# A change to a kernel

A Trainium2 kernel in raw Bass. Each change is traced through the code before it is run; then its result is given, and at the end why.

## The inputs

From the reference program:

~~~python
kernel_name = 'mk_perceiver_d1_seqx_r4_e1e522'
~~~

The reference program's inputs, by name, type and shape:

~~~text
x: float32 [64, 64, 256]
ctx_768: float32 [64, 256, 192]
L0_xattn_Wv: float32 [128, 256]
L0_xattn_bv: float32 [128]
L0_xattn_Wt: float32 [128, 192]
L0_xattn_bt: float32 [128]
L0_attn_wq: float32 [256, 256]
L0_attn_bq: float32 [256]
L0_attn_wk: float32 [256, 256]
L0_attn_bk: float32 [256]
L0_attn_wv: float32 [256, 256]
L0_attn_bv: float32 [256]
L0_attn_wo: float32 [256, 256]
L0_attn_bo: float32 [256]
L0_ffn_router_w: float32 [256, 14]
L0_ffn_w1: float32 [14, 256, 512]
L0_ffn_b1: float32 [14, 512]
L0_ffn_w2: float32 [14, 512, 256]
L0_ffn_b2: float32 [14, 256]
~~~

## The kernel

This version passes the check below. Parts that the changes do not touch are left out, as marked.

~~~python
from contextlib import ExitStack
import numpy as np
import concourse.bass as bass
from concourse import mybir
F32 = mybir.dt.float32
BF16 = mybir.dt.bfloat16
U32 = mybir.dt.uint32
I32 = mybir.dt.int32
ALU = mybir.AluOpType
ACT = mybir.ActivationFunctionType
AX = mybir.AxisListType
P = 128
B, S, D = 64, 64, 256
SC, DC, H = 256, 192, 128
NH, HD = 16, 16
E, F = 14, 512
NTOK = B * S
NT = NTOK // P
CB = DC - P
NB = NT // 2
# ... lines 21 to 23 left out
HC = P // HD
NPAIR = NH // 2
RG = P // 2
HG = RG // HD
VW = 2 * (HD + 1)
W2N = 16
W2C = E * FC * D // W2N
NSLOT = NTOK // P + E - 1
EVEN = -(-(NTOK // P + E // 2) // 4) * 4
REGION = NTOK + P
PAD0 = 8
REC = 264
R_RSTD, R_MEAN, R_VAR, R_PROB, R_TOK = D, D + 1, D + 2, D + 3, D + 4
NOWHERE = 1 << 20
# ... lines 38 to 43 stand in the diff
TURN = 4
GROUP = 4
DX = D + E
HEADT = 24
HEAD = -(-(HEADT * P - E * (P - 1)) // P)
LOOSE = 7
RECS = 8
LOG_SCALE = 2.0 ** -10
def need(engine, semaphore, value, most=None):
    if isinstance(value, int):
        if value <= 0:
            return
        if most is not None:
            value = min(value, most)
    engine.wait_ge(semaphore, value)
def run_steps(engine, step, first, last, lo=LO, hi=HI, turn=TURN):
    for i in range(first, lo):
        step(i, i % turn)
    with engine.Fori(0, (hi - lo) // turn) as n:
        for k in range(turn):
            step(n * turn + (lo + k), (lo + k) % turn)
    for i in range(hi, last):
        step(i, i % turn)
def live(t):
    return not isinstance(t, int) or 0 <= t < NT
def paired(t):
    return not isinstance(t, int) or 0 <= t < NB
# ... lines 71 to 78 left out
def arrivals(t, slot, ring, each):
    if isinstance(t, int):
        return each * (t // ring + 1)
    return (t - slot) * (each // ring) + each
# ... lines 83 to 86 left out
def build(nc, x, xT, ctxT, wvT, wtT, xb, wqT, wkT, avT, woT, bq, bk, bv, bo, boc, woN, routerT, w1, w2, b1T, b2, out):
    routed = nc.dram_tensor("routed", ((E + 1) * REGION, REC), F32).ap()
    deviations = nc.dram_tensor("deviations", (NB, P, 2), F32).ap()
    ctx = ExitStack()
    with ctx:
        def sb(name, shape, dtype=F32):
            return ctx.enter_context(nc.sbuf_tensor(name, shape, dtype))
        def sem(name):
            return ctx.enter_context(nc.semaphore(name))
# ... lines 96 to 105 left out
        def rows(t):
            return tok[:, bass.ds(t * D, D)]
# ... lines 108 to 145 left out
        std_b = arena[:, 2048:2048 + 4 * P].rearrange("p (s j) -> p s j", s=2)
        wvc_s = arena[:, 2048 + 4 * P:2048 + 4 * P + KC * H].rearrange("p (c h) -> p c h", c=KC)
        pair_rstd, pair_rvar, pair_std = (arena[:, 3072 + n * NT:3072 + (n + 1) * NT] for n in range(3))
# ... lines 149 to 153 left out
        vd = arena[:, 8192:8192 + 4 * NPAIR * VW].rearrange("p (s b n j) -> p s b n j", s=2, b=2, n=NPAIR)
# ... lines 155 to 162 left out
        pair_mv = sb("pair_mv", [P, 2, 2, 2])
        pair_vareps = sb("pair_vareps", [P, 2, 2])
        open_rstd = sb("open_rstd", [P, 2, 2])
        vnorm = sb("vnorm", [P, 2, 2])
        xn = sb("xn", [P, 2, D])
        xnT = sb("xnT", [P, 2, D])
        stats = sb("stats", [P, 2, 6])
        mv = sb("mv", [P, 2, 2, 2])
        mean = sb("mean", [P, NT])
        vareps = sb("vareps", [P, NT])
        rstd = sb("rstd", [P, NT])
# ... lines 174 to 180 stand in the diff
        smax = sb("smax", [P, NH])
        rsum = sb("rsum", [P, NH])
        o_n = sb("o_n", [P, D])
        ov = sb("ov", [P, D])
        dot = sb("dot", [P, NH])
        coef = sb("coef", [P, NH])
        along = sb("along", [P, D])
        o_f = sb("o_f", [P, 2, D])
        oT = sb("oT", [P, 2, D])
        stats3 = sb("stats3", [P, 6])
# ... lines 191 to 227 left out
        psum = ctx.enter_context(nc.psum_tensor("psum", [P, 8 * 512], F32))
        def bank(n, width=512):
            return psum[:, n * 512:n * 512 + width]
        fold = bank(1)[:, 400:400 + 4 * E].rearrange("p (n e) -> p n e", e=E)
        def turn_bank(t):
            return bank(5 if isinstance(t, int) and t < 2 else 1, D)
        def hid_bank(p):
            return bank(4 * (1 - p))
        def t_bank(p, b):
            return bank(4 + 2 * p + b)
# ... lines 238 to 244 stand in the diff
        y_out = [sem(f"y_out{n}") for n in range(4)]
        names = """
            first_made
            mask_made wv_in wt_in xb_in ctx_head_in consts_in zeroed consts_made vd_ones w2_in b2_in pads_out
            a_stats_raw a_stats a_vareps a_rstd a_std std_out a_xn a_xT_psum a_xT t_psum t_sbuf v_psum v_sbuf vsq_ok vnorm_unit
            vnorm_psum vnorm_sbuf dots_psum norms_kept norms_log norms_inv cos_sbuf tok_sum
            stats_raw stats_ok vareps_ok rstd_ok xn_ok xT_psum xT_ok qk_psum k_ok q_ok
            val_psum val_ok vv_ok vvsum_raw rvv_raw rvv_ok vd_ok kd_ok s_psum smax_ok centred exp_ok pT_psum pT_ok
            o_psum rsum_ok on_ok ov_ok dot_ok coef_ok along_ok of_ok oT_psum oT_ok wo_psum x3_ok
            bo_added stats3_raw stats3_ok vareps3_ok rstd3_ok std_ok l1_ok logit_ok
# ... lines 255 to 260 left out
        s = {n: sem(n) for n in names}
        block = ctx.enter_context(nc.Block())
        @block.sync
        def _(sp):
            rest = [(wq_s[:, :, :], wqT), (wk_s[:, :, :], wkT), (av_s[:, :, 0:D], avT), (wo_s[:, :, 0:D], woT),
                    (rt_s[:, :, :], routerT), (bq_s[:, :], bq), (bk_s[:, :], bk), (b1_s[:, :], b1T),
                    (woN_s[:, :, :], woN), (boc_s[:, :], boc),
                    (bv_s[:, :], bv.broadcast_to([P, D])), (bo_s[:, :], bo.broadcast_to([P, D]))]
            def load_x(i, k):
                need(sp, x_in[k], arrivals(i - 4, k, 4, 16))
                sp.dma_start(tok[:, bass.ds(i * 2 * D, 2 * D)].rearrange("p (j d) -> p j d", j=2),
                             x[bass.ds(i * 2 * P, 2 * P), :].rearrange("(j p) d -> p j d", j=2)).then_inc(x_in[k], 16)
            def load_tokens(i, k):
                if isinstance(i, int) and i == 6:
                    for to, source in rest:
                        sp.dma_start(to, source).then_inc(s["consts_in"], 16)
                if isinstance(i, int) and i == 0:
                    load_x(0, 0)
                    sp.dma_start(ctx_in_sb[:, 0, 0:2 * SC], ctxT[0, :, 0:2 * SC]).then_inc(s["ctx_head_in"], 16)
                    load_x(1, 1)
                    sp.dma_start(ctx_in_sb[:, 0, 2 * SC:CW], ctxT[0, :, 2 * SC:CW]).then_inc(ctx_in[0], 16)
                else:
                    need(sp, s["t_psum"], i - 3)
                    if not isinstance(i, int) or i >= TURNED:
                        sp.dma_start(xT_s[:, k], xT[bass.ds(i, 1)].rearrange("o p j -> (o p) j")).then_inc(ctx_in[k], 16)
                    sp.dma_start(ctx_in_sb[:, k], ctxT[bass.ds(i, 1)].rearrange("o p j -> (o p) j"))\
# ... lines 287 to 293 stand in the diff
            sp.wait_ge(s["zeroed"], ZEROED)
            def attention_moves(i, k):
                p = k % 2
                if isinstance(i, int) and i == LO - 1:
                    sp.wait_ge(s["cos_sbuf"], NB)
                if live(i):
                    need(sp, s["s_psum"], i - 1)
                if isinstance(i, int) and i >= LO + W2N:
                    sp.wait_ge(s["x3_ok"], E)
                    for e in range(2 * (i - LO - W2N), min(2 * (i - LO - W2N) + 2, E)):
                        sp.dma_start(b2_s[:, e * D:(e + 1) * D], b2[e:e + 1, :].broadcast_to([P, D]))\
                            .then_inc(s["b2_in"], 16)
# ... lines 306 to 317 stand in the diff
                    for r in range(RING):
                        sp.wait_ge(rec_out[r], arrivals(NT - RING + r, r, RING, 16))
                e = sp.value_load(expert_tab[0:1, bass.ds(i, 1)], min_val=0, max_val=E - 1)
                at = sp.value_load(base_tab[0:1, bass.ds(i, 1)], min_val=0, max_val=E * REGION)
                def load_record():
                    need(sp, s["g_y"], i - RECS + 1)
                    need(sp, s["g_token"], i - RECS + 1)
                    sp.dma_start(slot_rec[:, k, :], routed[bass.ds(at, P), :]).then_inc(rec_in[k], 16)
                def load_w1():
                    need(sp, s["g_hT_psum"], i - 3)
                    sp.dma_start(w1_s[:, k % 4, :], w1[bass.ds(e, 1)].rearrange("o p j -> (o p) j"))\
# ... lines 329 to 335 left out
                if isinstance(i, int) and i == part[1] - 1:
                    for t in range(i - 3, i + 1):
                        sp.wait_ge(y_out[t % 4], arrivals(t, t % 4, 4, 16))
            run_steps(sp, attention_moves, 0, NT - 1, LO, LO + W2N)
            sp.wait_ge(s["head_ok"], 2)
            sp.wait_ge(s["pads_out"], 16)
            for r in range(RING):
                sp.wait_ge(rec_out[r], arrivals(HEADT - RING + r, r, RING, 16))
            load_slot(0, 0, (0, EVEN))
            attention_moves(NT - 1, (NT - 1) % TURN)
            run_slots(sp, load_slot, 0, 0, used_tab, 1)
        @block.gpsimd
        def _(pool):
# ... lines 349 to 353 left out
            for tile, value in ((pair_rstd, LOG_SCALE ** 0.5), (pair_rvar, LOG_SCALE)):
                pool.memset(tile[:, 0:2 * TURNED], value).then_inc(s["vnorm_unit"], 1)
            def later_consts(i):
                if 4 <= i < 6:
                    half = 2 * NPAIR * VW
# ... lines 359 to 367 left out
                elif i == 2:
                    pool.memset(head_of[:, :, :], 1.0).then_inc(s["mask_made"], 1)
                    pool.wait_ge(s["mask_made"], 1)
                    pool.affine_select(out=head_of[:, :, :], in_=head_of[:, :, :], compare_op=ALU.is_gt, fill=0.0, base=1,
                                       pattern=[[-HD, HG], [-RG, 2]], channel_multiplier=1).then_inc(s["mask_made"], 1)
                    pool.wait_ge(s["mask_made"], 2)
                    pool.affine_select(out=head_of[:, :, :], in_=head_of[:, :, :], compare_op=ALU.is_gt, fill=0.0, base=HD,
                                       pattern=[[HD, HG], [RG, 2]], channel_multiplier=-1).then_inc(s["mask_made"], 1)
# ... lines 376 to 386 left out
            def context_step(j, k):
                p, q = k % 2, k % 2
                def deviation(n, p):
                    pair = bass.ds(n * 2, 2)
                    need(pool, s["a_stats"], n + 1)
                    need(pool, s["a_rstd"], n - 1)
                    need(pool, s["a_std"], n - TURNED - 1)
                    pool.tensor_scalar(pair_vareps[:, p], pair_mv[:, p, :, 1], LN_EPS, 1.0 / LOG_SCALE, ALU.add, ALU.mult)\
                        .then_inc(s["a_vareps"], 1)
                    need(pool, s["a_vareps"], n + 1)
                    pool.tensor_tensor(pair_rstd[:, pair], pair_vareps[:, p], mhalf[:, :].broadcast_to([P, 2]), ALU.pow)\
                        .then_inc(s["a_rstd"], 1)
                    need(pool, s["a_rstd"], n + 1)
                    pool.tensor_tensor(pair_rvar[:, pair], pair_rstd[:, pair], pair_rstd[:, pair], ALU.mult)
                    pool.tensor_tensor(pair_std[:, pair], pair_vareps[:, p], pair_rstd[:, pair], ALU.mult)\
                        .then_inc(s["a_std"], 1)
                n = j + TURNED
                if isinstance(j, int) and 0 <= n < TURNED:
                    need(pool, s["a_stats"], n + 1)
                    pool.tensor_tensor(pair_vareps[:, p], pair_mv[:, p, :, 1], eps[:, :].broadcast_to([P, 2]), ALU.add)\
                        .then_inc(s["a_vareps"], 1)
                    need(pool, s["a_vareps"], n + 1)
# ... lines 409 to 416 stand in the diff
                    need(pool, s["stats_ok"], b + 1)
                    pool.tensor_tensor(vareps[:, pair], mv[:, 1 - p, :, 1], eps[:, :].broadcast_to([P, 2]), ALU.add)\
                        .then_inc(s["vareps_ok"], 1)
                    pool.tensor_copy(mean[:, pair], mv[:, 1 - p, :, 0])
                    need(pool, s["vareps_ok"], b + 1)
                    pool.tensor_tensor(rstd[:, pair], vareps[:, pair], mhalf[:, :].broadcast_to([P, 2]), ALU.pow)\
                        .then_inc(s["rstd_ok"], 1)
                    need(pool, s["rstd_ok"], b + 1)
                    pool.tensor_tensor(std[:, pair], vareps[:, pair], rstd[:, pair], ALU.mult).then_inc(s["std_ok"], 1)
                if paired(j):
# ... lines 427 to 432 stand in the diff
                y, w, x = i - 3, i - 4, i - 9
                sent = [x] if live(x) else []
                if isinstance(i, int) and i >= HEADT + 5:
                    sent = [x for x in (2 * i - 38, 2 * i - 37) if x < HEADT]
                def settled(x, r):
                    grouped = x + GROUP - r % GROUP
                    need(pool, s["pos_ok"], grouped)
                    need(pool, s["prob_ok"], grouped)
                    need(pool, s["token_ok"], grouped)
                    need(pool, s["rstd3_ok"], grouped)
                def send(x, r):
                    if isinstance(x, int):
                        settled(x, r)
                    pool.indirect_dma_start(out=routed, out_offset=bass.IndirectOffsetOnAxis(ap=pos[:, r, :], axis=0),
# ... lines 447 to 449 left out
                if live(y):
                    need(pool, s["on_ok"], y + 1)
                    pool.tensor_tensor(ov[:, :], o_n[:, :], v_s[:, (k - 3) % 4, :], ALU.mult).then_inc(s["ov_ok"], 1)
                if live(y):
                    need(pool, s["coef_ok"], y + 1)
                    v_y = v_s[:, (k - 3) % 4, :].rearrange("p (h d) -> p h d", h=NH)
                    pool.tensor_tensor(along[:, :].rearrange("p (h d) -> p h d", h=NH), v_y,
                                       coef[:, :].unsqueeze(2).broadcast_to([P, NH, HD]), ALU.mult)\
                        .then_inc(s["along_ok"], 1)
                if live(w) and k % GROUP == GROUP - 1:
                    r = slice((k - 7) % RING, (k - 7) % RING + GROUP)
                    need(pool, s["stats3_ok"], w + 1)
                    pool.tensor_tensor(vareps3[:, :], rec[:, r, R_VAR], eps[:, :].broadcast_to([P, GROUP]), ALU.add)\
                        .then_inc(s["vareps3_ok"], GROUP)
                    pool.tensor_copy(rec[:, r, R_TOK].bitcast(U32), token_ids[:, bass.ds(w - 3, GROUP)])\
                        .then_inc(s["token_ok"], GROUP)
                    need(pool, s["vareps3_ok"], w + 1)
                    pool.tensor_tensor(rec[:, r, R_RSTD], vareps3[:, :], mhalf[:, :].broadcast_to([P, GROUP]), ALU.pow)\
                        .then_inc(s["rstd3_ok"], GROUP)
                if live(i):
                    need(pool, s["xn_ok"], i + 1)
# ... lines 471 to 473 left out
                if live(i):
                    need(pool, s["val_ok"], i + 1)
                    need(pool, s["vvsum_raw"], i)
                    pool.tensor_tensor(vv[:, :], v_s[:, k % 4, :], v_s[:, k % 4, :], ALU.mult).then_inc(s["vv_ok"], 1)
                return send
            run_steps(pool, context_step, -4, NB - 1, 6, 10)
# ... lines 480 to 482 left out
            context_step(NB - 1, NB - 1)
            attention_step(1, 1)
            context_step(NB, NB)
            run_steps(pool, attention_step, 2, NT + 2, RLO, RHI, RING)
            def expert_step(i, k, part):
# ... lines 488 to 491 left out
                if within(t, part):
                    need(pool, rec_in[n], arrivals(t, n, RECS, 16))
                    if not isinstance(t, int) or t >= 4:
                        need(pool, y_out[r], arrivals(t - 4, r, 4, 16))
# ... lines 496 to 499 left out
                if isinstance(i, int) and i == HEAD:
                    for n in range(HEAD - 3, HEAD):
                        pool.wait_ge(y_out[n % 4], arrivals(n, n % 4, 4, 16))
                pool.indirect_dma_start(
                    out=out, out_offset=bass.IndirectOffsetOnAxis(ap=token_of[:, q, :], axis=0),
# ... lines 505 to 523 left out
        def _(dve):
            dve.wait_ge(s["first_made"], 5)
            def ones_of_values():
                dve.wait_ge(s["zeroed"], ZEROED)
                for q in range(2):
                    for b in range(2):
                        dve.memset(vd[0:S, q, b, :, HD:HD + 1], 1.0).then_inc(s["vd_ones"], 1)
                        dve.memset(vd[S:P, q, b, :, VW - 1:VW], 1.0).then_inc(s["vd_ones"], 1)
                dve.memset(ends[:, :, :], 0.0).then_inc(s["vd_ones"], 1)
            def context_step(j, k):
# ... lines 534 to 536 left out
                def normalise():
                    need(dve, s["a_rstd"], t + 1)
                    need(dve, s["a_xT_psum"], t - 1)
                    for h in range(2):
                        made = dve.tensor_scalar(pair_xn[:, p, h * D:(h + 1) * D], rows(t * 2 + h), pair_mv[:, p, h, 0:1],
                                                 open_rstd[:, p, h:h + 1], ALU.subtract, ALU.mult)
                    made.then_inc(s["a_xn"], 1)
                def raw_statistics(n, r, p):
                    need(dve, x_in[r], arrivals(n, r, 4, 16))
                    need(dve, s["a_vareps"], n - 1)
                    for h in range(2):
                        raw = dve.bn_stats(pair_stats[:, p, h], rows(n * 2 + h))
                    raw.then_inc(s["a_stats_raw"], 1)
                def statistics(n, p):
                    need(dve, s["a_stats_raw"], n + 1)
                    for h in range(2):
                        whole = dve.bn_aggr(pair_mv[:, p, h, :], pair_stats[:, p, h])
                    whole.then_inc(s["a_stats"], 1)
                opening = isinstance(j, int) and j < 0
                if opening:
                    if paired(t):
                        normalise()
                    raw_statistics(j + TURNED, k, q)
                    statistics(j + TURNED, q)
                if isinstance(j, int) and j == 0:
                    normalise()
                if isinstance(j, int) and j == -3:
                    dve.wait_ge(s["csum_psum"], 1)
                    dve.scalar_tensor_tensor(wvc_s[:, :, :], bank(2, H).unsqueeze(1).broadcast_to([P, KC, H]), -1.0 / D,
                                             wv_s[:, :, :], ALU.mult, ALU.add).then_inc(s["centre_ok"], 1)
                if paired(v) and not (isinstance(v, int) and v < TURNED):
                    need(dve, s["v_psum"], v + 1)
                    need(dve, s["dots_psum"], v - 1)
                    need(dve, std_in[p], arrivals(v - TURNED, p, 2, 16))
                    if isinstance(v, int) and v == TURNED:
                        dve.wait_ge(s["first_made"], 6)
                    dve.scalar_tensor_tensor(vT[:, p, :].rearrange("f (h t) -> f h t", h=2),
                                             std_b[:, p, :].rearrange("f (t h) -> f h t", h=2), xbs_s[:, :],
                                             bank(p, 2 * P).rearrange("f (h t) -> f h t", h=2), ALU.mult, ALU.add)\
                        .then_inc(s["v_sbuf"], 1)
                def norm_of_v(j, q, column):
                    need(dve, s["vnorm_psum"], j + 1)
                    need(dve, s["norms_kept"], j - 1)
                    dve.tensor_tensor(vnorm[:, q, :], bank(column)[:, 2 * P:2 * P + 2], pair_rvar[:, bass.ds(j * 2, 2)],
                                      ALU.mult).then_inc(s["vnorm_sbuf"], 1)
                if paired(j) and not (isinstance(j, int) and j < TURNED):
                    need(dve, s["a_std"], j - TURNED + 1)
                    norm_of_v(j, q, q)
                if paired(b):
# ... lines 586 to 592 left out
                        whole = dve.bn_aggr(mv[:, p, h, :], stats[:, h, :])
                    whole.then_inc(s["stats_ok"], 1)
                if paired(j):
                    need(dve, s["dots_psum"], j + 1)
                    need(dve, s["norms_log"], j - 1)
                    need(dve, s["vnorm_sbuf"], j + 1)
                    for h in range(2):
                        kept = dve.tensor_scalar(norm[:, q, h * SC:(h + 1) * SC], bank(2)[:, h * SC:(h + 1) * SC],
                                                 vnorm[:, q, h:h + 1], LOG_SCALE * COS_EPS ** 2, ALU.mult, ALU.max)
                    kept.then_inc(s["norms_kept"], 1)
                if paired(v) and isinstance(v, int) and v < TURNED:
# ... lines 604 to 612 stand in the diff
                    dve.scalar_tensor_tensor(av_s[:, :, D:DX], fold[:, 0:1, :].broadcast_to([P, KC, E]), -1.0 / D,
                                             rt_s[:, :, :], ALU.mult, ALU.add).then_inc(s["centre_ok"], 1)
                    dve.wait_ge(s["centre_ok"], 2)
                    dve.tensor_tensor(bor_s[:, :, :], av_s[:, :, D:DX],
                                      boc_s[:, :].unsqueeze(2).broadcast_to([P, KC, E]), ALU.mult).then_inc(s["bor_ok"], 1)
                if isinstance(v, int) and v == NB - 2:
                    dve.wait_ge(s["fold_psum"], 1)
                    dve.tensor_copy(wo_s[:, :, D:DX], fold[:, 1:1 + KC, :]).then_inc(s["fold_ok"], 1)
                    dve.tensor_copy(lbias[:, :], fold[:, 3, :]).then_inc(s["fold_ok"], 1)
                    dve.wait_ge(s["fold_ok"], 2)
                if paired(j):
                    need(dve, s["norms_inv"], j + 1)
                    need(dve, s["tok_sum"], j - 1)
                    for h in range(2):
                        c = slice(h * SC, (h + 1) * SC)
                        made = dve.scalar_tensor_tensor(cos[:, q, c], rnorm[:, q, c], pair_rstd[:, bass.ds(j * 2 + h, 1)],
                                                        bank(3)[:, c], ALU.mult, ALU.mult)
                    made.then_inc(s["cos_sbuf"], 1)
                if isinstance(j, int) and j == NB - 4:
                    ones_of_values()
            def attention_step(i, k, parts=("tile", "ranked", "lcs", "routes", "probs"), aside=()):
# ... lines 634 to 645 left out
                o_ps = bank(7, NH * (HD + 1)).rearrange("p (h d) -> p h d", h=NH)
                rank_ps = bank(7)[:, 400:400 + GROUP * E].rearrange("p (t e) -> p t e", t=GROUP)
                def each(column):
                    return column.unsqueeze(2).broadcast_to([P, GROUP, E])
                experts = iota_e[:, :].unsqueeze(1).broadcast_to([P, GROUP, E])
                if live(y):
                    need(dve, s["o_psum"], y + 1)
                    dve.reciprocal(rsum[:, :], o_ps[:, :, HD]).then_inc(s["rsum_ok"], 1)
                if "counts" in aside:
                    aside["counts"]()
                if live(w):
                    need(dve, s["wo_psum"], w + 1)
                    need(dve, s["bo_added"], w + 1)
                    if not isinstance(w, int) or w >= RING:
                        need(dve, rec_out[r], arrivals(w - RING, r, RING, 16))
# ... lines 661 to 664 left out
                if live(y):
                    need(dve, s["rsum_ok"], y + 1)
                    dve.tensor_tensor(o_n[:, :].rearrange("p (h d) -> p h d", h=NH), o_ps[:, :, 0:HD],
                                      rsum[:, :].unsqueeze(2).broadcast_to([P, NH, HD]), ALU.mult)\
                        .then_inc(s["on_ok"], 1)
                if live(w):
                    need(dve, s["x3_ok"], w + 1)
                    dve.bn_stats(stats3[:, :], rec[:, r, 0:D]).then_inc(s["stats3_raw"], 1)
                if gather:
                    need(dve, s["logit_ok"], w + 1)
                    dve.tensor_reduce(lmax[:, :], logit[:, :, :], AX.X, ALU.max).then_inc(s["lmax_ok"], GROUP)
                if live(w):
                    need(dve, s["stats3_raw"], w + 1)
                def normalise(t, p):
                    if isinstance(t, int):
                        need(dve, s["std_ok"], t // 2 + 1 if t < RLO else NB)
# ... lines 681 to 688 stand in the diff
                    need(dve, s["rstd3_ok"], of_last)
                    need(dve, s["expl_ok"], of_last - GROUP)
                    dve.tensor_tensor(lcs[:, :, :], lc[:, :, :], each(rec[:, done, R_RSTD]), ALU.mult)\
                        .then_inc(s["lcs_ok"], GROUP)
                if ranks:
                    need(dve, s["rank_psum"], of_last)
                    dve.tensor_tensor(ranked[:, :, :], rank_ps, onehot[:, :, :], ALU.mult)\
                        .then_inc(s["ranked_ok"], GROUP)
                if gather:
                    need(dve, s["lmax_ok"], of_group)
                    dve.tensor_tensor(lc[:, :, :], logit[:, :, :], each(lmax[:, :]), ALU.subtract)\
# ... lines 700 to 740 left out
                if live(i):
                    need(dve, s["val_psum"], i + 1)
                    need(dve, s["along_ok"], i - 3)
                    dve.tensor_tensor(v_s[:, k % 4, :], bank(6, D), bv_s[:, :], ALU.add).then_inc(s["val_ok"], 1)
# ... lines 745 to 757 left out
                if live(i):
                    dve.scalar_tensor_tensor(l1[:, k % GROUP, :], bank(6)[:, D:DX], std[:, bass.ds(i, 1)], lbias[:, :],
# ... lines 760 to 763 left out
                s_ps = psum[:, 0:NH * S].rearrange("p (h j) -> p h j", h=NH)
# ... lines 765 to 775 left out
                if live(u):
                    need(dve, s["smax_ok"], u + 1)
                    need(dve, s["pT_psum"], u - 1)
                    if isinstance(u, int) and u == 0:
                        dve.wait_ge(s["tok_sum"], NB)
                    dve.tensor_tensor(prob[:, (k - 1) % 2, :].rearrange("p (h j) -> p h j", h=NH), s_ps,
                                      smax[:, :].unsqueeze(2).broadcast_to([P, NH, S]), ALU.subtract)\
                        .then_inc(s["centred"], 1)
            run_steps(dve, context_step, -4, NB - 3, 6, 10)
            attention_step(-1, 3)
            context_step(NB - 3, NB - 3)
            context_step(NB - 2, NB - 2)
            dve.wait_ge(s["consts_made"], CONSTS)
            attention_step(0, 0)
            context_step(NB - 1, NB - 1)
            attention_step(1, 1)
            context_step(NB, NB)
# ... lines 793 to 810 left out
            def head_plan():
# ... lines 812 to 822 left out
                plan(dve.tensor_tensor(passed_head[:, :, :],
                                       ends[0:1, at, PAD0:].unsqueeze(1).broadcast_to([1, HEAD, E]),
                                       slot_row[0:1, :].unsqueeze(2).broadcast_to([1, HEAD, E]), ALU.is_lt))
                settle()
            def head_tables():
                plan(dve.tensor_reduce(expert_head[:, :], passed_head[:, :, :], AX.X, ALU.add))
                plan(dve.tensor_tensor(risen_head[:, :, :], passed_head[:, :, :],
                                       growth[0:1, :].unsqueeze(1).broadcast_to([1, HEAD, E]), ALU.mult))
# ... lines 831 to 876 left out
            def normalise_slot(t, r):
                need(dve, rec_in[r], arrivals(t, r, RECS, 16))
# ... lines 879 to 881 left out
            def finish_slot(u, r):
                p, q = r % 2, r % 4
                e = dve.value_load(expert_tab[0:1, bass.ds(u, 1)], min_val=0, max_val=E - 1)
                need(dve, s["g_y_psum"], u + 1)
                dve.tensor_tensor(ysum[:, p, :], bank(2 + p, D), b2_s[:, bass.ds(e * D, D)], ALU.add)\
                    .then_inc(s["g_ysum"], 1)
                need(dve, s["g_ysum"], u + 1)
                if not isinstance(u, int) or u >= 4:
                    need(dve, y_out[q], arrivals(u - 4, q, 4, 16))
# ... lines 891 to 936 left out
        def _(act):
            act.dma_start(wt_s[:, :, :], wtT).then_inc(s["wt_in"], 16)
            act.dma_start(wv_s[:, :, :], wvT).then_inc(s["wv_in"], 16)
            act.dma_start(xb_s[:, :], xb).then_inc(s["xb_in"], 16)
            act.preload_act_table_set("natural_log_exp_and_others")
            act.wait_ge(s["xb_in"], 16)
            act.wait_ge(s["first_made"], 5)
            act.activation(xbs_s[:, :], xbv_s, ACT.Copy, scale=LOG_SCALE ** 0.5).then_inc(s["first_made"], 1)
            def context_step(i, k):
                t, p, n, q, w = i, k % 2, i + 1, (k + 1) % 2, i - 2
                if paired(w):
                    need(act, s["norms_kept"], w + 1)
                    need(act, s["cos_sbuf"], w - 1)
# ... lines 950 to 967 stand in the diff
                        need(act, s["v_psum"], t + 1)
                        need(act, s["dots_psum"], t - 1)
                        act.activation(vT[:, p, :], bank(1, 2 * P), ACT.Identity, bias=xbv_s).then_inc(s["v_sbuf"], 1)
                        act.activation(vsq[:, p, :], bank(1, 2 * P), ACT.Square, bias=xbv_s).then_inc(s["vsq_ok"], 1)
                    else:
                        need(act, s["v_sbuf"], t + 1)
                        act.activation(vsq[:, p, :], vT[:, p, :], ACT.Square).then_inc(s["vsq_ok"], 1)
                if paired(n) and isinstance(n, int) and n < TURNED:
                    need(act, s["a_xT_psum"], n + 1)
                    need(act, s["v_psum"], n - 1)
                    act.activation(pair_xnT[:, q, :], bank(0), ACT.Copy).then_inc(s["a_xT"], 1)
                if isinstance(n, int) and n == NB:
                    attention_step(-1, 3)
                if paired(t):
# ... lines 982 to 985 left out
            def copy_probabilities(v, p):
                need(act, s["pT_psum"], v + 1)
                need(act, s["o_psum"], v - 1)
                act.activation(probT[:, p, :], psum[:, 1024:2048], ACT.Copy).then_inc(s["pT_ok"], 1)
            def route_exponents(z):
                need(act, s["lcs_ok"], z + 1)
                need(act, s["lsum_ok"], z - 3)
                act.activation(expl[:, :, :], lcs[:, :, :], ACT.Exp).then_inc(s["expl_ok"], GROUP)
            def copy_output(y, q):
                need(act, s["oT_psum"], y + 1)
                need(act, s["wo_psum"], y - 1)
                act.activation(oT[:, q, :], bank(5, D), ACT.Copy).then_inc(s["oT_ok"], 1)
            def exponentiate(u, q):
# ... lines 999 to 1011 stand in the diff
                p, t, u, v, y, z = k % 2, i + 1, i - 1, i - 2, i - 3, i - 5
                if live(i):
                    need(act, s["qk_psum"], i + 1)
                    for c in range(KC):
                        last = act.activation(kT[:, p, c * P:(c + 1) * P], bank(4)[:, c * P:(c + 1) * P],
                                              ACT.Identity, bias=bk_s[:, c:c + 1])
                    last.then_inc(s["k_ok"], 1)
                if live(v):
                    copy_probabilities(v, p)
                if live(z) and k % GROUP == 0:
# ... lines 1022 to 1030 left out
                def spread_keys(places):
                    for g in places:
                        last = act.activation(kd[:, p, :, :, g * S:(g + 1) * S],
                                              kT[:, p, :].rearrange("p (c b j) -> p c b j", c=KC, b=2), ACT.Copy,
# ... lines 1035 to 1039 left out
                if live(t):
                    need(act, s["xT_psum"], t + 1)
                    need(act, s["val_psum"], t - 1)
                    act.activation(xnT[:, 1 - p, :], bank(5, D), ACT.Copy).then_inc(s["xT_ok"], 1)
# ... lines 1044 to 1049 left out
            run_steps(act, context_step, -1, NB, 4, 12)
            context_step(NB, NB)
# ... lines 1052 to 1055 left out
            context_step(NB + 1, NB + 1)
            run_steps(act, attention_step, 1, NT, RLO)
            def copy_slot(t, q):
                need(act, s["g_xT_psum"], t + 1)
                need(act, s["g_hT_psum"], t - 1)
                act.activation(xgT[:, q, :], turn_bank(t), ACT.Copy).then_inc(s["g_xT"], 1)
            def gelu_slot(i, p, e):
                need(act, s["g_hT_psum"], i + 1)
                need(act, s["g_y_psum"], i - 1)
                for f in range(FC):
                    last = act.activation(hidT[:, p, f * P:(f + 1) * P], hid_bank(p)[:, f * P:(f + 1) * P], ACT.Gelu,
                                          bias=b1_s[:, bass.ds(e * FC + f, 1)])
                last.then_inc(s["g_hT"], 1)
            def expert_of(i):
                return act.value_load(expert_tab[0:1, bass.ds(i, 1)], min_val=0, max_val=E - 1)
# ... lines 1071 to 1110 left out
        def _(pe):
# ... lines 1112 to 1118 left out
            def turn(tile, source, signal):
                for c in range(KC):
                    mm = pe.transpose(tile[:, c * P:(c + 1) * P], source[:, c * P:(c + 1) * P], ident[:, :])
                mm.then_inc(signal, 1)
            def context_step(i, k):
# ... lines 1124 to 1130 left out
                if paired(t):
# ... lines 1132 to 1143 left out
                    raw = not (isinstance(t, int) and t < TURNED)
                    if raw:
                        need(pe, s["vnorm_sbuf"], t - 1)
                        if isinstance(t, int) and t == TURNED:
                            pe.wait_ge(s["a_xT"], TURNED)
# ... lines 1149 to 1151 left out
                    need(pe, s["v_sbuf"], t)
                    if isinstance(t, int) and t == NB - 2:
                        pe.wait_ge(s["bor_ok"], 1)
                    if isinstance(t, int) and t == NB - 1:
# ... lines 1156 to 1164 left out
                if isinstance(n, int) and 0 <= n < TURNED:
# ... lines 1166 to 1172 left out
                if paired(u) and not (isinstance(u, int) and u < TURNED):
                    norm_of_v(u, q, q)
                if isinstance(n, int) and n == NB:
                    pe.wait_ge(s["t_sbuf"], NB - 1)
                    attention_step(-1, 3)
                if paired(t):
# ... lines 1179 to 1182 left out
                if paired(u):
# ... lines 1184 to 1187 left out
                    for b in range(2):
                        h = slice(b * S, (b + 1) * S)
                        pe.matmul(bank(2)[h, :], ones[:, h], tsq[:, q, b * 2 * SC:(b + 1) * 2 * SC], start=True, stop=True)
                    for j in range(2):
                        for b in range(2):
                            h = slice(b * S, (b + 1) * S)
                            mm = pe.matmul(bank(3)[h, j * SC:(j + 1) * SC], vT[:, q, j * P + b * S:j * P + (b + 1) * S],
                                           tT[:, q, (2 * b + j) * SC:(2 * b + j + 1) * SC], start=True, stop=True)
                    mm.then_inc(s["dots_psum"], 1)
                if paired(t) and isinstance(t, int) and t < TURNED:
                    norm_of_v(t, p, 1)
                if isinstance(t, int) and t == NB - 3:
                    pe.wait_ge(s["consts_in"], 16 * RESTS)
                    pe.wait_ge(s["v_sbuf"], t + 1)
# ... lines 1202 to 1204 left out
                if isinstance(t, int) and t == NB - 2:
# ... lines 1206 to 1213 left out
            def turn_probabilities(v, p):
                need(pe, s["exp_ok"], v + 1)
                need(pe, s["pT_ok"], v)
                for n in range(NPAIR):
                    mm = pe.transpose(psum[:, 1024 + n * P:1024 + (n + 1) * P], prob[:, p, n * P:(n + 1) * P],
                                      ident[:, :])
                mm.then_inc(s["pT_psum"], 1)
            def turn_output(y, q):
                need(pe, s["of_ok"], y + 1)
                turn(bank(5), o_f[:, q, :], s["oT_psum"])
            def rank_group(last):
# ... lines 1225 to 1229 left out
                pe.matmul(rank_ps, ones16[:, :], earlier[:, :].unsqueeze(1).broadcast_to([P, GROUP, E]),
# ... lines 1231 to 1238 left out
            def weigh_values(v, p):
                need(pe, s["pT_ok"], v + 1)
                need(pe, s["vd_ok"], v + 1)
                need(pe, s["on_ok"], v)
                for n in range(NPAIR):
                    for b in range(2):
                        h = slice(b * S, (b + 1) * S)
                        mm = pe.matmul(bank(7)[h, n * VW:(n + 1) * VW], probT[:, p, n * P + b * S:n * P + (b + 1) * S],
                                       vd[:, p, b, n, :], start=True, stop=True)
# ... lines 1248 to 1255 left out
            def attention_step(i, k):
                p, t, u, v, y, w = k % 2, i + 1, i - 1, i - 2, i - 3, i - 4
                def scores(c):
                    q = (k - 1) % 2
                    for b in range(2):
                        h = slice(b * S, (b + 1) * S)
                        for g in range(2):
                            r = slice(g * RG, (g + 1) * RG)
                            mm = pe.matmul(bank(g)[h, c * HG * S:(c + 1) * HG * S],
                                           qT[r, q, c * P + b * S:c * P + (b + 1) * S], kd[r, q, c, b, :],
# ... lines 1266 to 1277 left out
                if isinstance(i, int) and i == NT:
                    before_scores()
                    all_scores()
                    return
                if live(i):
                    need(pe, s["xT_ok"], i + 1)
                    need(pe, s["q_ok"], i)
                    for m, weight in enumerate((wk_s, wq_s)):
                        for c in range(KC):
                            at = (m * KC + c) * P
                            for d in range(KC):
# ... lines 1289 to 1296 stand in the diff
                    need(pe, s["logit_ok"], i - 3)
                    if isinstance(i, int) and i == 0:
                        pe.wait_ge(s["t_sbuf"], NB)
                    for d in range(KC):
# ... lines 1301 to 1306 stand in the diff
                    turn_output(y, (k - 3) % 2)
                if live(w) and k % GROUP == GROUP - 1:
                    need(pe, s["on_ok"], v)
                    rank_group(w)
                if isinstance(i, int) and i == HEADT + 4:
                    need(pe, s["on_ok"], v)
                    count_experts(HEADT, s["head_psum"])
                if live(v):
# ... lines 1315 to 1321 stand in the diff
                    turn(bank(5), xn[:, 1 - p, :], s["xT_psum"])
                if live(y):
                    need(pe, s["l1_ok"], i + 1, NT)
                    project(y, (k - 3) % 2)
            run_steps(pe, context_step, -1, NB, 8, 12)
            pe.wait_ge(s["consts_made"], CONSTS)
            attention_step(0, 0)
            context_step(NB, NB)
            pe.wait_ge(s["vnorm_sbuf"], NB)
            attention_step(1, 1)
            pe.wait_ge(s["cos_sbuf"], NB)
            run_steps(pe, attention_step, 2, NT + 1)
            def expert_of(u):
                return pe.value_load(expert_tab[0:1, bass.ds(u, 1)], min_val=0, max_val=E - 1)
            def first_layer(i, r):
# ... lines 1337 to 1339 left out
                need(pe, w1_in[r], arrivals(i, r, 4, 16))
# ... lines 1341 to 1345 left out
            def turn_slot(t, q):
                need(pe, s["g_xg"], t + 1)
                need(pe, s["g_xT"], t)
                turn(turn_bank(t), xg[:, q, :], s["g_xT_psum"])
            def second_layer(u, q, e):
                need(pe, s["g_hT"], u + 1)
                need(pe, s["g_ysum"], u - 1)
                for f in range(FC):
                    mm = pe.matmul(bank(2 + q, D), hidT[:, q, f * P:(f + 1) * P],
                                   w2_s[:, bass.ds(e * (FC * D) + f * D, D)], start=f == 0, stop=f == FC - 1)
                mm.then_inc(s["g_y_psum"], 1)
            pe.wait_ge(s["xT_ok"], NT)
            pe.wait_ge(s["oT_ok"], NT - 3)
            turn_slot(0, 0)
            turn_probabilities(NT - 2, 0)
# ... lines 1361 to 1370 left out
            turn_probabilities(NT - 1, 1)
# ... lines 1372 to 1426 left out
def in_order(a):
    n = a.reshape(KC, 2, HG, HD, -1).transpose(1, 0, 2, 3, 4)
    return np.ascontiguousarray(n.reshape(a.shape))
def lay_out(x, ctx_768, L0_xattn_Wv, L0_xattn_bv, L0_xattn_Wt, L0_xattn_bt, L0_attn_wq, L0_attn_bq, L0_attn_wk,
# ... lines 1431 to 1434 left out
    ctx = ctx_768.reshape(NB, 2, 2, SC, DC)
    wt = L0_xattn_Wt.T
    return {
        "x": np.ascontiguousarray(x.reshape(NTOK, D)),
        "xT": np.ascontiguousarray(x.reshape(NB, 2 * P, KC, P).transpose(0, 3, 2, 1).reshape(NB, P, KC * 2 * P)),
        "ctxT": np.concatenate([ctx[..., :P].transpose(0, 4, 2, 1, 3).reshape(NB, P, 4 * SC),
                                ctx[..., P:].transpose(0, 2, 4, 1, 3).reshape(NB, P, 2 * SC)], axis=2),
# ... lines 1442 to 1460 left out
def kernel(**inputs):
# ... lines 1462 to 1469 left out
    return result.results[0]["out"].reshape(B, S, D)
~~~

## The check

Each version is built for the chip and then run in the instruction-level simulator with its race detector on. The run must end, and the outputs must be finite and agree with the reference within bounds. A version can fail by a data race, a semaphore race, a deadlock, NaN or inf, wrong values, a read of memory that it has not written, or a refusal by the build. The simulator fills memory that was never written with NaN and refuses most reads of bytes that still belong to an earlier tile. The race detector takes semaphore waits and drains, with what follows from them, as order. Queue order serves between TensorE's matmuls and transposes, except in the row-tile case below; on another engine it does not order a compute instruction's write after an earlier compute instruction's read, whatever the distance. It also counts as data races, when nothing orders them, two engines on one PSUM bank and 32-partition quadrant, reads included; two matmuls from different row tiles of one tiling mode into one bank and quadrant; and two Pool instructions in which different Q7 cores both read or both write the same 16 partitions, the cores being counted from each operand's start partition. A wait on an engine's compute instruction covers its earlier compute instructions. Most reads of SBUF or PSUM bytes last written under another tensor's name are refused, padding included.

## Change 1, to the kernel above

~~~diff
--- before.py
+++ after.py
@@ -38,6 +38,7 @@
 LN_EPS, ATT_EPS, COS_EPS = 1e-5, 1e-8, 1e-8
 ZEROED, CONSTS = 4, 12
 TURNED = 4
+AHEAD = 5
 LO, HI = 8, 28
 RING, RLO, RHI = 8, 12, 28
 RESTS = 12
@@ -174,7 +175,6 @@
         qT = sb("qT", [P, 2, KC * P])
         kT = sb("kT", [P, 2, KC * P])
         v_s = sb("v_s", [P, 4, D])
-        v_swap = sb("v_swap", [P, 2, D])
         vv = sb("vv", [P, D])
         vvsum = sb("vvsum", [P, NH])
         rvv = sb("rvv", [P, 4, NH])
@@ -238,7 +238,6 @@
         x_in = [sem(f"x_in{n}") for n in range(4)]
         ctx_in = [sem(f"ctx_in{n}") for n in range(4)]
         std_in = [sem(f"std_in{n}") for n in range(2)]
-        swap_in = [sem(f"swap_in{n}") for n in range(2)]
         rec_out = [sem(f"rec_out{n}") for n in range(RING)]
         rec_in = [sem(f"rec_in{n}") for n in range(RECS)]
         w1_in = [sem(f"w1_in{n}") for n in range(4)]
@@ -287,7 +286,21 @@
                         .then_inc(ctx_in[k], 16)
                 if paired(i + 2):
                     load_x(i + 2, (k + 2) % 4)
+                def turned(n):
+                    return isinstance(n, int) and not TURNED <= n < NB
+                if not turned(i):
+                    need(sp, s["a_std"], i - TURNED + 1)
+                    sp.dma_start(deviations[bass.ds(i, 1)].rearrange("o p h -> (o p) h"), pair_std[:, bass.ds(i * 2, 2)])\
+                        .then_inc(s["std_out"], 16)
+                if not turned(i - 1):
+                    spread_deviations(i - 1, (k - 1) % 2)
+            def spread_deviations(n, q):
+                need(sp, s["std_out"], arrivals(n - TURNED, 0, 1, 16))
+                need(sp, s["v_sbuf"], n - 1)
+                sp.dma_start(std_b[:, q, :], deviations[bass.ds(n, 1)].rearrange("o p h -> o (p h)").broadcast_to([P, 2 * P]))\
+                    .then_inc(std_in[q], 16)
             run_steps(sp, load_tokens, 0, NB, 8, 12)
+            spread_deviations(NB - 1, (NB - 1) % 2)
             sp.wait_ge(s["consts_made"], CONSTS)
             sp.dma_start(routed.rearrange("(e r) c -> r e c", r=REGION)[0:P],
                          pad_rec[:, :].unsqueeze(1).broadcast_to([P, E + 1, REC])).then_inc(s["pads_out"], 16)
@@ -306,12 +319,6 @@
                 if not isinstance(i, int):
                     sp.dma_start(w2_s[:, bass.ds((i - LO) * W2C, W2C)],
                                  w2[bass.ds(i - LO, 1)].rearrange("o p j -> (o p) j")).then_inc(s["w2_in"], 16)
-                if live(i):
-                    need(sp, s["val_ok"], i + 1)
-                    need(sp, s["vd_ok"], i - 1)
-                    for b in range(2):
-                        sp.dma_start(v_swap[(1 - b) * S:(2 - b) * S, p, :], v_s[b * S:(b + 1) * S, k, :])\
-                            .then_inc(swap_in[p], 16)
             def load_slot(i, k, part):
                 if isinstance(i, int) and i == HEAD:
                     sp.wait_ge(s["plan_ok"], 3)
@@ -409,8 +416,6 @@
                     need(pool, s["a_xn"], n - 1)
                     pool.tensor_tensor(open_rstd[:, p], pair_vareps[:, p], mhalf[:, :].broadcast_to([P, 2]), ALU.pow)\
                         .then_inc(s["a_rstd"], 1)
-                if paired(n) and not (isinstance(j, int) and j < 0):
-                    deviation(n, p)
                 b = j - 1
                 if paired(b):
                     pair = bass.ds(b * 2, 2)
@@ -427,6 +432,10 @@
                     need(pool, s["cos_sbuf"], j + 1)
                     both = tok[:, bass.ds(j * 2 * D, 2 * D)]
                     pool.tensor_tensor(both, both, cos[:, q, :], ALU.add).then_inc(s["tok_sum"], 1)
+                if isinstance(j, int) and j == 0:
+                    deviation(TURNED, 0)
+                if paired(j + AHEAD) and not (isinstance(j, int) and j < 0):
+                    deviation(j + AHEAD, 1 - p)
                 if isinstance(j, int) and -2 <= j < 6:
                     later_consts(j + 2)
             def attention_step(i, k):
@@ -604,9 +613,12 @@
                     if v == 0:
                         dve.wait_ge(s["vnorm_unit"], 2)
                     norm_of_v(v, p, 1)
-                if paired(j + TURNED) and not opening:
-                    raw_statistics(j + TURNED, k, q)
-                    statistics(j + TURNED, q)
+                if isinstance(j, int) and j == 0:
+                    raw_statistics(TURNED, 0, 0)
+                    statistics(TURNED, 0)
+                if paired(j + AHEAD) and not opening:
+                    raw_statistics(j + AHEAD, (k + AHEAD) % 4, p)
+                    statistics(j + AHEAD, p)
                 if isinstance(v, int) and v == NB - 3:
                     dve.wait_ge(s["consts_in"], 16 * RESTS)
                     dve.wait_ge(s["csum_psum"], 2)
@@ -681,8 +693,10 @@
                     need(dve, s["xT_psum"], t - 1)
                     dve.tensor_scalar(xn[:, p, :], rows(t), mean[:, bass.ds(t, 1)], rstd[:, bass.ds(t, 1)],
                                       ALU.subtract, ALU.mult).then_inc(s["xn_ok"], 1)
-                if live(t) and not (isinstance(t, int) and t == 1):
+                if live(t) and not (isinstance(t, int) and t in (1, 2)):
                     normalise(t, (k + 1) % 2)
+                if isinstance(i, int) and i == 0:
+                    normalise(2, 0)
                 if isinstance(i, int) and i == -1:
                     normalise(1, 1)
                 if scales:
@@ -950,18 +964,6 @@
                     act.activation(rnorm[:, p, :], norm[:, p, :], ACT.Ln).then_inc(s["norms_log"], 1)
                     need(act, s["norms_log"], w + 1)
                     act.activation(rnorm[:, p, :], rnorm[:, p, :], ACT.Exp, scale=-0.5).then_inc(s["norms_inv"], 1)
-                def turned(x):
-                    return isinstance(x, int) and x < TURNED
-                if paired(n) and not turned(n):
-                    need(act, s["std_out"], arrivals(n - TURNED, 0, 1, 16))
-                    need(act, s["v_sbuf"], n - 1)
-                    act.dma_start(std_b[:, q, :],
-                                  deviations[bass.ds(n, 1)].rearrange("o p h -> o (p h)").broadcast_to([P, 2 * P]))\
-                        .then_inc(std_in[q], 16)
-                if paired(i + 2) and not turned(i + 2):
-                    need(act, s["a_std"], i + 2 - TURNED + 1)
-                    act.dma_start(deviations[bass.ds(i + 2, 1)].rearrange("o p h -> (o p) h"),
-                                  pair_std[:, bass.ds(i * 2 + 4, 2)]).then_inc(s["std_out"], 16)
                 if paired(t):
                     need(act, s["vnorm_psum"], t - 1)
                     if isinstance(t, int) and t < TURNED:
@@ -999,13 +1001,13 @@
                 need(act, s["centred"], u + 1)
                 act.activation(prob[:, q, :], prob[:, q, :], ACT.Exp, scale=HD ** -0.5).then_inc(s["exp_ok"], 1)
             def spread_values(u, q, r):
-                need(act, swap_in[q], arrivals(u, q, 2, 32))
+                need(act, s["val_ok"], u + 1)
                 need(act, s["o_psum"], u - 1)
                 def heads(tile, odd):
                     return tile.rearrange("p (n o d) -> p n o d", n=NPAIR, o=2)[:, :, odd]
                 act.activation(vd[0:S, q, 0, :, 0:HD], heads(v_s[0:S, r, :], 0), ACT.Copy)
-                act.activation(vd[S:P, q, 0, :, HD + 1:VW - 1], heads(v_swap[S:P, q, :], 1), ACT.Copy)
-                act.activation(vd[0:S, q, 1, :, 0:HD], heads(v_swap[0:S, q, :], 0), ACT.Copy)
+                act.activation(vd[S:P, q, 0, :, HD + 1:VW - 1], heads(v_s[0:S, r, :], 1), ACT.Copy)
+                act.activation(vd[0:S, q, 1, :, 0:HD], heads(v_s[S:P, r, :], 0), ACT.Copy)
                 act.activation(vd[S:P, q, 1, :, HD + 1:VW - 1], heads(v_s[S:P, r, :], 1), ACT.Copy)\
                     .then_inc(s["vd_ok"], 1)
             def attention_step(i, k):
@@ -1289,8 +1291,9 @@
                                 mm = pe.matmul(bank(4)[:, at:at + P], weight[:, d, c * P:(c + 1) * P],
                                                xnT[:, p, d * P:(d + 1) * P], start=d == 0, stop=d == KC - 1)
                     mm.then_inc(s["qk_psum"], 1)
+                ramp = isinstance(i, int) and i < 3
                 before_scores()
-                if live(v):
+                if live(v) and not ramp:
                     turn_probabilities(v, p)
                 if live(i):
                     need(pe, s["l1_ok"], i)
@@ -1301,6 +1304,12 @@
                         mm = pe.matmul(bank(6, DX), xnT[:, p, d * P:(d + 1) * P], av_s[:, d, :], start=d == 0,
                                        stop=d == KC - 1)
                     mm.then_inc(s["val_psum"], 1)
+                if ramp:
+                    need(pe, s["xn_ok"], t + 1)
+                    need(pe, s["xT_ok"], t)
+                    turn(bank(5), xn[:, 1 - p, :], s["xT_psum"])
+                if live(v) and ramp:
+                    turn_probabilities(v, p)
                 all_scores()
                 if live(y):
                     need(pe, s["xT_ok"], i + 1, NT)
@@ -1315,7 +1324,7 @@
                     if k % GROUP == 0:
                         need(pe, s["ranked_ok"], i - 4)
                     weigh_values(v, p)
-                if live(t):
+                if live(t) and not ramp:
                     need(pe, s["xn_ok"], t + 1)
                     need(pe, s["xT_ok"], t)
                     need(pe, s["oT_ok"], y + 1)
~~~

### Trace

1. Hunks in order.
- Constant `AHEAD = 5`.
- `v_swap` (SBUF) and `swap_in` (two semaphores) removed.
- SP `load_tokens` gains the DMA `pair_std` -> `deviations[i]` (increments `std_out`) and `spread_deviations(i - 1)` (DRAM -> `std_b[:, q]`, increments `std_in[q]`), with one more spread after the loop.
- SP loses the two swap DMAs and the waits on `val_ok` and `vd_ok`.
- Pool `deviation` moves from `j + 4` to `j + 5`, with `deviation(TURNED, 0)` added at j = 0.
- DVE raw statistics move likewise, into `pair_stats`, `pair_mv`.
- DVE `normalise(2, 0)` moves to i = 0 (`xn[:, 0]`).
- ACT loses the two deviation DMAs and their waits.
- ACT `spread_values` reads `v_s` for all four quarters.
- PE gets `ramp` for i < 3: the turn of token t into bank 5 comes before the probabilities and scores.

2. Values spread. The old DMA put `v_s[b*S:(b+1)*S]` into `v_swap[(1-b)*S:(2-b)*S]`, so `v_swap[S:P]` equalled `v_s[0:S]` and `v_swap[0:S]` equalled `v_s[S:P]`. The new operands match: 64 partitions in and 64 out, at starts 0 and 64. The Trainium skill does not give a rule that input and output must start on one partition for ScalarE. The data is written before the read by `need(act, s["val_ok"], u + 1)`.

3. Can `v_s` be overwritten under that ACT read? DVE writes slot k % 4 for token i after `need(dve, s["along_ok"], i - 3)`, so along(i-4) is done. That instruction follows `coef_ok` and hence the output normalised from `o_psum`; `weigh_values` for that token waits for `vd_ok`. The ACT reads are therefore over. Closed.

4. Statistics slots. At DVE j = 0, `statistics(4, 0)` and `statistics(5, p)` run. `std_in[p]` and `normalise` pair p with the odd index there, so 5 uses slot 1, and Pool's `deviation(j + 5, 1 - p)` is also slot 1. The x ring is (0+5)%4 = 1, which `load_x(5)` fills at SP i = 3.
Does `statistics(5)` overwrite `pair_mv[:, 1]` while `normalise()` of t = 3 in the same step still reads it? The wait `need(dve, s["a_stats_raw"], 6)` is on a later DVE instruction and covers the normalisation. Pool's read of pair 3 is covered by `a_vareps >= n-1 = 4`. Closed.

5. Do the longer leads deadlock? DVE j = 0 needs x(5). SP i = 3 needs `t_psum >= 0`, which is no wait. At DVE j = 3, x(8) is loaded at SP i = 6, behind i = 5's `deviation` (`a_std >= 2`, Pool j = 0) and `spread_deviations(4)` (`v_sbuf >= 3`, pairs that ACT makes). In a middle trip, SP i = 10 needs `a_std >= 7`, pair 10, from Pool j = 5. That needs `cos_sbuf` 6, which needs v(5), spread at SP i = 6. No cycle appears.

6. Ramp. For i = 0, PE turns t = 1 into bank 5 after `xn_ok >= 2`, `xT_ok >= 1`. For i = 1, t = 2 after `xn_ok >= 3`, which DVE supplies at i = 0 once `xT_psum >= 1`, given by PE's step -1. For i = 2, t = 3 needs `xn_ok >= 4`, from DVE step 2; `xn[:, 1]` is freed by `xT_psum >= 2`. `oT` does not use bank 5 yet, since y = i - 3 < 0, so the dropped `oT_ok` wait was empty there. Closed on printed lines.

7. Deviation DMAs, removed side. At ACT step i the old code waited for pair n = i+1: `std_out >= 16*(i+1-4+1) = 16*(i-2)`. Only afterwards did it issue pair i+2. Pairs 4..i+1 had then been issued, i-2 transfers, 16*(i-2) in all. The threshold was the whole of what could have arrived.

8. New side, by hand.
- SP i = 4: issues deviation 4; `turned(3)` is true, so no spread. Issued total 16.
- SP i = 5: issues deviation 5 after `a_std >= 2`. Issued total 32. Then `spread_deviations(4, 0)` waits `std_out >= arrivals(0, 0, 1, 16) = 16`.
- SP i = 6: issued total 48, wait for pair 5 at 32.
- Middle, i = 10: deviations 4..10 give 7*16 = 112; the wait for pair 9 is 6*16 = 96.
- After the loop, `spread_deviations(NB - 1, ...)` waits 16*(15-4+1) = 192, with all 12 transfers issued, so this one is exact.
Every spread but the last waits 16 short of the amount outstanding.

9. Is deviation i-1 known to have landed before deviation i is issued? Between the two issues SP runs `spread_deviations(i - 2)`, whose `std_out` wait at best names pair i-2, then the loads for i, whose waits are on `t_psum` and on `x_in` of older pairs, and then `need(sp, s["a_std"], i - TURNED + 1)`. That is a Pool increment fed by statistics and `cos_sbuf` of pair i-5, which reaches back only to the spread of pair i-4. At i = 5 there is no `std_out` wait at all between deviations 4 and 5. Nothing orders them.

10. Does one queue order the increments? The Trainium skill's DMA page says completion is not FIFO per issuing engine, and that two DMAs in flight sharing one semaphore can satisfy a wait early, because the later one's engine completions fill the count. At i = 5, 10 increments from deviation 4 and 6 from deviation 5 would make 16. The wait can be met by different increments, and `spread_deviations(4)` could then read DRAM bytes of pair 4 not yet written.

11. Could `need(sp, s["v_sbuf"], n - 1)` close it? For n = 4 it is 3, earned by ACT's pairs 0..2, with no link to the deviation. For n = 9 it is 8, pair 7, whose `std_in` does not imply deviation 9. Not closed.

12. Weighing. The v spread, statistics lead and ramp hold. The `std_out` wait at SP i = 5 is ambiguous on every schedule, because two 16-count DMAs are unordered on one semaphore and the threshold is for the first alone. The DRAM read-before-write follows from the same cause, so the semaphore race should be met first. The forecast is a semaphore race on `std_out`.

Verdict before the run: it fails with a semaphore race (chance of passing: 7 in 100).

### Result

The version failed with a semaphore race.

~~~text
SemaphoreRace: SP (I-80) waits for semaphore $152 std_out >= 16, which can be met by SP (I-71) (incremented it to 16) and also by SP (I-78) (incremented it to 32): on hardware the wait may pass after either.
~~~

## Trying a fix

Steps 8 to 10 found it: SP (I-78), deviation 5, is issued before SP (I-80), the `std_out >= 16` wait meant for deviation 4, SP (I-71). The repair here puts the spread of pair `i - 1` before deviation `i`, so each wait equals the total issued.

~~~diff
--- before.py
+++ after.py
@@ -289,10 +289,10 @@
                 def turned(n):
                     return isinstance(n, int) and not TURNED <= n < NB
+                if not turned(i - 1):
+                    spread_deviations(i - 1, (k - 1) % 2)
                 if not turned(i):
                     need(sp, s["a_std"], i - TURNED + 1)
                     sp.dma_start(deviations[bass.ds(i, 1)].rearrange("o p h -> (o p) h"), pair_std[:, bass.ds(i * 2, 2)])\
                         .then_inc(s["std_out"], 16)
-                if not turned(i - 1):
-                    spread_deviations(i - 1, (k - 1) % 2)
             def spread_deviations(n, q):
                 need(sp, s["std_out"], arrivals(n - TURNED, 0, 1, 16))
~~~

At step i the spread waits for 16*(i-4) with exactly i-4 deviations issued, in the counted loop too, and deviation i follows that wait. The last spread still waits for all 12. Only deviation i moves later, and its sole reader is the next spread, so no new cycle appears. `std_in` stays guarded by `v_sbuf`. The remaining risk is a second fault in the statistics lead, the ramp or the cross-partition ACT copies. Chance of passing: 79 in 100.

The patched version passed the check.

The run confirms the order; the patched version was not run on a chip. The patch cures the fault. It gives up one overlap: store i can no longer be in flight while SP waits for store i - 1. Two semaphores alternating by pair, with counts to match, would be another place to mend and could keep that overlap; this was not tried. The value spread, lead and ramp stay, though no run tested them alone.

## Why change 1 failed

The deciding rule is on the Trainium skill's DMA page: completion is not FIFO per issuing engine, and two DMAs in flight on one semaphore can fill a wait early. Before the change, ACT waited for all the stores issued so far and only then issued the next pair's. By that page a chip could load `std_b` from `deviations` bytes not yet landed (not run).

The trace in hindsight. The forecast was right, by the true cause. Steps 7 to 10 decided it, and they hold. Step 4 rested on left-out lines for the DVE's `t`, `p` and `q`, and step 6 only on printed users of bank 5. The patched version keeps the value spread without `v_swap`, the five-pair lead and the ramp, so the check raised nothing against those.

To carry over. When a change moves or reorders DMAs that share one counting semaphore, or the waits on it, list issues and waits in program order. Check every increment that a wait does not count: it must be ordered after the wait, or after the increments that the wait counts. With neither, as here with the next DMA already issued and a wait 16 short, the wait is ambiguous, even on a single queue.
